# A change to a kernel

A Trainium2 kernel in raw Bass. Each change is traced through the code before it is run; then its result is given, and at the end why.

## The inputs

From the reference program:

~~~python
kernel_name = 'mk_seq_postln_d1_jaxref_r8_83fcb6'
~~~

The reference program's inputs, by name, type and shape:

~~~text
L0_attn_X: float32 [1, 2048, 256]
L0_attn_Wq: float32 [256, 256]
L0_attn_bq: float32 [256]
L0_attn_Wk: float32 [256, 256]
L0_attn_bk: float32 [256]
L0_attn_Wv: float32 [256, 256]
L0_attn_bv: float32 [256]
L0_attn_Wo: float32 [256, 256]
L0_attn_bo: float32 [256]
L0_ffn_w_gate: int8 [256, 1024]
L0_ffn_w_up: int8 [256, 1024]
L0_ffn_w_down: int8 [1024, 256]
L0_ffn_s_gate: float32 [1024]
L0_ffn_s_up: float32 [1024]
L0_ffn_s_down: float32 [256]
~~~

## The kernel

This version passes the check below. Parts that the changes do not touch are left out, as marked.

~~~python
import math
import numpy as np
import concourse.bass as bass
from concourse import mybir
from contextlib import ExitStack
def layer_program(nc, X, Wq, bq, Wk, bk, Wv, bv, Wo, bo, w_gate, w_up, w_down, s_gate, s_up, s_down, out):
    f32, f32r, bf16 = mybir.dt.float32, mybir.dt.float32r, mybir.dt.bfloat16
    i8, i32 = mybir.dt.int8, mybir.dt.int32
    ALU = mybir.AluOpType
    ACT = mybir.ActivationFunctionType
    AXX = mybir.AxisListType.X
    MAX_ACROSS = bass.bass_isa.ReduceOp.max
    P = 128
    S, HID = X.shape[1], X.shape[2]
    NH = 16
    HD = HID // NH
    INTER = s_gate.shape[0]
    KO = HID // P
    TT = S // P
    CW = 512
    CH = S // CW
    TPC = TT // CH
    MT = INTER // P
    HPB = P // HD
    NQ = 4
    QUADS = NH // NQ
    STEPS = CH * QUADS
    UPS = TT
    UW = CW // HD
    SHIFT_ROWS = 2
    PROD = 1 + SHIFT_ROWS
    ROWS = PROD + 3 * HD
    HALF = 64
    VW = HD + 1
    NSLOT = 2
    HALVES = 6
    SCALE = float(HD) ** -0.5
    SAFE = 40.0
    EPS = 1e-5
    POLY = [0.4982859140894164613, 0.35375531691484622205, 0.10783493581371737526, 0.038644725022105762576,
            -0.0003985434765180381617, 0.0018775767000199889862]
    MONIC = [p / POLY[5] for p in POLY[:5]]
    EXP_FACTOR = 2.0 / POLY[5]
    TO_BITS = SCALE * math.log2(math.e) * 2 ** 23
    LOWEST = -126.0 * 2 ** 23
    FRACTION, ONE, EXPONENT, BIAS = 0x007FFFFF, 0x3F800000, 0x7F800000, 0x40000000
    with ExitStack() as ctx:
        arena_at = (nc.sbuf_base + 63) // 64 * 64
        place_at = [arena_at]
        def place(name, shape, dt, at=None):
            size = int(np.prod(shape[1:])) * {f32: 4, f32r: 4, i32: 4, bf16: 2, i8: 1}[dt]
            where = place_at[0] if at is None else at
            if at is None:
                place_at[0] += (size + 63) // 64 * 64
            return nc.alloc_sbuf_tensor_at(name, shape, dt, offset=where)
        def region(size):
            at = place_at[0]
            place_at[0] += size
            return at
        KB = 1024
# ... lines 61 to 71 left out
        sdown_b = place("sdown_b", [P, HID], f32)
# ... lines 73 to 85 left out
        stats = place("stats", [P, TT, 6], f32)
        mean_var = place("mean_var", [P, TT, 2], f32)
        var_eps = place("var_eps", [P, TPC], f32)
        rstd = place("rstd", [P, TT], f32)
        neg_mean = place("neg_mean", [P, TT], f32)
        warm = place("warm", [P, TPC], f32)
        log_factor = place("log_factor", [P, 1], f32)
        minus_half = place("minus_half", [P, TPC], f32)
# ... lines 94 to 96 left out
        x_by = x_tok[:].rearrange("p (j c) n -> p j c n", c=CH)
        at_parts = region(32 * KB)
        k_part = [place(f"k_part{i}", [P, 2, S], f32r, at_parts + 16 * KB * i) for i in range(KO)]
        wd = place("wd", [P, MT, HID], f32r, at_parts + 16 * KB)
        r_tmp = place("r_tmp", [P, TPC, HID], f32, at_parts + 24 * KB)
        out_tmp = place("out_tmp", [P, TPC, HID], f32, at_parts + 28 * KB)
# ... lines 103 to 115 left out
        h_hi = place("h_hi", [P, MT, CW], f32r, at + 16 * KB)
        h_lo = place("h_lo", [P, MT, CW], f32r, at + 32 * KB)
# ... lines 118 to 127 left out
        at_dram = nc.dram_tensor("at_dram", [CH, HD, NH, VW, UW], f32).ap()
        ps = ctx.enter_context(nc.psum_tensor("ps", [P, 8, CW], f32))
        ACC = 6
        def sem(name):
            return ctx.enter_context(nc.semaphore(name))
# ... lines 133 to 190 left out
        ln1_sum = sem("ln1_sum")
# ... lines 192 to 197 left out
        yt_ready = sem("yt_ready")
        gate_up_psum = sem("gate_up_psum")
        gate_up_free = sem("gate_up_free")
        silu_done = sem("silu_done")
        h_hi_ready = sem("h_hi_ready")
        h_ready = sem("h_ready")
        down_psum = sem("down_psum")
        down_free = sem("down_free")
        ln2_sum = sem("ln2_sum")
        ln2_stat = sem("ln2_stat")
        ln2_gate = sem("ln2_gate")
        ln2_aggr = sem("ln2_aggr")
        ln2_var = sem("ln2_var")
        ln2_rstd = sem("ln2_rstd")
        ln2_ready = sem("ln2_ready")
        tail_sum = sem("tail_sum")
        tail_mean = sem("tail_mean")
        tail_scaled = sem("tail_scaled")
        stored = sem("stored")
        block = ctx.enter_context(nc.Block())
        x_view = X.rearrange("a (j d c u) n -> (a j) d u c n", d=CH, c=CH, u=UW)
        out_view = out.rearrange("a (j d c u) n -> (a c) d u j n", d=CH, c=CH, u=UW)
        FFN_BANK = 7
        SCALE_AT, WO_AT, TURN_AT = 7, 10, 13
        LAST = CH - 1
        QK = [(c, k) for c in range(CH) for k in (0, 2, 1, 3)]
        NQK = len(QK)
        QK_BANKS = 4
        X_BANK = 6
        WARM_BANK, WARM_BEFORE, WARM_BEHIND = 5, 24, 8
        V_BANK = [4, 5, 2, 3, 4, 5, 7, 6]
        NORM_BANK = [6, 7, 0, 1]
        LAST_SQUARES = NQK - 4
        QUERY = 16 * 2 * NQ
        SHIFT = 16 * NQ
        def loaded(s):
            return QUERY + (s // 2) * (QUERY + SHIFT)
        def keys_of(quad):
            return 16 * 2 * NQ * 2 if quad == 0 else 16 * (2 * NQ + 2)
        def poly_tiles(s):
            if s < 2:
                return []
            if s > QUADS and s % QUADS == 1:
                return [10]
            if s > QUADS and s % QUADS == 2:
                return [4, 10]
            return [2, 7, 12]
        def value_order(s):
            behind = {2: 6, 4: 8, 7: 11, 10: 15, 12: 15}
            late = {behind[kt]: kt for kt in poly_tiles(s)}
            others = [kt for kt in range(UPS) if kt not in poly_tiles(s)]
            return [late[i] if i in late else others.pop(0) for i in range(UPS)]
        ORDER = [value_order(s) for s in range(STEPS)]
        BY_POLY = [2 * (UPS * s + kt) for s in range(STEPS) for kt in poly_tiles(s)]
        POLY_NO = {g: n for n, g in enumerate(BY_POLY)}
        BY_ACT = [g for g in range(2 * UPS * STEPS) if g not in POLY_NO]
        ACT_NO = {g: n for n, g in enumerate(BY_ACT)}
        def products_of(g):
            s, kt = g // 2 // UPS, g // 2 % UPS
            return UPS * s + (kt if g % 2 else ORDER[s].index(kt)) + 1
        def part_of(c, k, part):
            if k < 2:
                return qy[:, c, k, part, :]
            return k_part[k - 2][:, part, c * CW:(c + 1) * CW]
        @block.sync
        def _(sp):
            def load_weight(i, w):
                sp.dma_start(w_raw[:, i, :].rearrange("p (k n) -> p k n", k=KO),
                             w.rearrange("(k p) n -> p k n", p=P)).then_inc(w_loaded[i], 16)
            def load_x(j):
                for d in range(CH):
                    sp.dma_start(x_tok[UW * d:UW * (d + 1), TPC * j:TPC * (j + 1), :], x_view[j, d]
                                 ).then_inc(x_loaded[j], 16)
# ... lines 271 to 313 left out
            def load_queries(s, slot, done):
                for hh in range(NQ):
                    load_q(s, slot, hh, done)
            def load_shift(s, slot, done):
                for hh in range(NQ):
                    at, row = HALF * (hh % 2) + 1, NQ * s + hh
                    sp.dma_start(q_slot[slot].bitcast(f32)[at:at + SHIFT_ROWS, hh // 2, :],
                                 shift.bitcast(f32)[row:row + 1, :, :]).then_inc(done, 16)
            def move_out(s):
                c = s // QUADS
                for hh in range(NQ):
                    sp.dma_start(at_dram[c, :, NQ * (s % QUADS) + hh, :, :].rearrange("r d u -> d r u"),
                                 attn_q[s % 2][32 * hh:32 * hh + VW, :, :]).then_inc(at_put[s % 2], 16)
            def move_in(c):
                for i in range(2):
                    sp.wait_ge(at_put[i], 16 * NQ * (QUADS // 2) * (c + 1))
                if c:
                    sp.wait_ge(wo_psum, 2 * c)
                for ko in range(KO):
                    sp.dma_start(at32[:, ko, :, :], at_dram[c, HPB * ko:HPB * (ko + 1), :, :, :]
                                 .rearrange("r h d u -> (r h) d u")).then_inc(at_moved, 16)
# ... lines 335 to 374 left out
                if s % QUADS == QUADS - 1:
                    move_in(s // QUADS)
            for c in range(LAST):
                sp.wait_ge(ln2_ready, c + 1)
                for d in range(CH):
                    sp.dma_start(out_view[c, d], out_tmp[UW * d:UW * (d + 1), :, :]).then_inc(stored, 16)
            for b in range(2):
                sp.wait_ge(ln2_ready, LAST + b + 1)
                sp.wait_ge(tail_scaled, b + 1)
                for d in range(2):
                    sp.dma_start(out_view[LAST, d, :, 2 * b:2 * b + 2, :], out_tmp[UW * d:UW * (d + 1), 2 * b:2 * b + 2, :]
                                 ).then_inc(stored, 16)
            sp.wait_ge(stored, 16 * CH * (LAST + 2))
        @block.gpsimd
        def _(pool):
            steps = [0]
            def then(instruction):
                steps[0] += 1
                instruction.then_inc(pool_step, 1)
                pool.wait_ge(pool_step, steps[0])
            then(nc.gpsimd.memset(ident[:], 0.0))
            nc.gpsimd.affine_select(out=ident[:], in_=ident[:], compare_op=ALU.not_equal, fill=1.0, base=0,
                                    pattern=[[-1, P]], channel_multiplier=1).then_inc(consts_ready, 1)
            then(nc.gpsimd.memset(head_sum[:], 1.0))
            then(nc.gpsimd.affine_select(out=head_sum[:], in_=head_sum[:], compare_op=ALU.is_ge, fill=0.0, base=0,
                                         pattern=[[-HD, 32]], channel_multiplier=1))
            nc.gpsimd.affine_select(out=head_sum[:], in_=head_sum[:], compare_op=ALU.is_ge, fill=0.0, base=HD - 1,
                                    pattern=[[HD, 32]], channel_multiplier=-1).then_inc(consts_ready, 1)
            nc.gpsimd.memset(minus_half[:], -0.5).then_inc(warm_ready, 1)
            pool.wait_ge(warm_ready, 1)
            for half in range(2):
                nc.gpsimd.memset(k_stack[0].bitcast(f32)[HALF * half:HALF * half + PROD, :, :], 1.0
                                 ).then_inc(ones_ready, 1)
                pool.wait_ge(ones_ready, half + 1)
            pool.wait_ge(w_ready, 3)
            nc.gpsimd.memset(v_all[:, :, :, HD:VW], 1.0).then_inc(v_ones, 1)
            for n in range(LAST_SQUARES):
                c, k = QK[n]
                part = part_of(c, k, 0).bitcast(f32)
                pool.wait_ge(hi_ready, n + 1)
                nc.gpsimd.tensor_tensor(squares[:, k, c * CW:(c + 1) * CW], part, part, ALU.mult
                                        ).then_inc(squares_pool, 1)
            pool.wait_ge(norms_ready, 3)
            nc.gpsimd.partition_all_reduce(norm_all[:], norm_qk[:], P, MAX_ACROSS).then_inc(norms_reduced, 1)
            pool.wait_ge(bo_loaded, 16)
            pool.wait_ge(xt_ready, 2 * CH)
            for t in range(0, TT, 2):
                nc.gpsimd.tensor_tensor(x_tok[:, t:t + 2, :], x_tok[:, t:t + 2, :],
                                        bo_b[:].unsqueeze(1).to_broadcast([P, 2, HID]), ALU.add
                                        ).then_inc(bo_added, 1)
            def ln1_power(c):
                pool.wait_ge(ln1_var, c + 1)
                nc.gpsimd.tensor_tensor(rstd[:, TPC * c:TPC * (c + 1)], var_eps[:], minus_half[:], ALU.pow
                                        ).then_inc(ln1_rstd, 1)
            pool.wait_ge(late_loaded, 16 * 3)
            for c in range(LAST):
                ln1_power(c)
            pool.wait_ge(scores_ready, 2 * UPS * (STEPS - QUADS + 1))
            nc.gpsimd.tensor_copy(wg[:], gate8[:].bitcast(i8)).then_inc(ffn_w_ready, 1)
            nc.gpsimd.tensor_copy(wu[:], up8[:].bitcast(i8)).then_inc(ffn_w_ready, 1)
            pool.wait_ge(poly_done, len(BY_POLY))
            nc.gpsimd.tensor_copy(wd[:], down8[:].bitcast(i8)).then_inc(ffn_w_ready, 1)
            ln1_power(LAST)
            for c in range(LAST):
                pool.wait_ge(ln2_var, c + 1)
                nc.gpsimd.tensor_tensor(rstd[:, 0:TPC], var_eps[:], minus_half[:], ALU.pow).then_inc(ln2_rstd, 1)
            pool.wait_ge(down_free, 2 * LAST + 1)
            nc.gpsimd.tensor_tensor(r_tmp[:, 0:2, :], r_tmp[:, 0:2, :], x_by[:, 0:2, LAST, :], ALU.add
                                    ).then_inc(tail_sum, 1)
            for b in range(2):
                pool.wait_ge(ln2_var, LAST + b + 1)
                nc.gpsimd.tensor_tensor(rstd[:, 2 * b:2 * b + 2], var_eps[:, 2 * b:2 * b + 2],
                                        minus_half[:, 0:2], ALU.pow).then_inc(ln2_rstd, 1)
        @block.scalar
        def _(act):
            act.dma_start(w_raw[:, 0, :].rearrange("p (k n) -> p k n", k=KO),
                          Wq.rearrange("(k p) n -> p k n", p=P)).then_inc(w_loaded[0], 16)
            for d in range(2, CH):
                act.dma_start(x_tok[UW * d:UW * (d + 1), 0:TPC, :], x_view[0, d]).then_inc(x_loaded[0], 16)
            act.dma_start(bq_c[:], bq.rearrange("(k p) -> p k", p=P),
                          allow_slow_non_contiguous=True).then_inc(bias_loaded, 16)
            act.dma_start(bk_c[:], bk.rearrange("(k p) -> p k", p=P),
                          allow_slow_non_contiguous=True).then_inc(bias_loaded, 16)
            act.wait_ge(warm_ready, 1)
            nc.scalar.activation(warm[:], minus_half[:], ACT.Exp).then_inc(warm_ready, 1)
            def hi_of_w(i):
                act.wait_ge(w_loaded[i], 16)
                nc.scalar.copy(w_hi[:, i, :, :], w_raw[:, i, :].rearrange("p (k n) -> p k n", k=KO)
                               ).then_inc(w_hi_ready, 1)
            def hi_of_x(c):
                for ko in range(KO):
                    t = KO * c + ko
                    act.wait_ge(xt_psum, t + 1)
                    nc.scalar.copy(xt_hi[:, ko, c * CW:(c + 1) * CW], ps[:, X_BANK + ko, :]
                                   ).then_inc(xt_hi_ready, 1)
# ... lines 470 to 473 left out
            for n, (c, k) in enumerate(QK):
                b_c = bq_c if k < 2 else bk_c
                if n == 0:
                    act.wait_ge(bias_loaded, 16 * 2)
                act.wait_ge(proj_psum, n + 1)
                nc.scalar.activation(part_of(c, k, 0), ps[:, n % QK_BANKS, :], ACT.Identity,
                                     bias=b_c[:, k % 2:k % 2 + 1]).then_inc(hi_ready, 1)
                if n >= LAST_SQUARES:
                    act.wait_ge(hi_ready, n + 1)
                    nc.scalar.activation(squares[:, k, c * CW:(c + 1) * CW], part_of(c, k, 0).bitcast(f32), ACT.Square
                                         ).then_inc(squares_act, 1)
                if n % 4 == 1 and c + 1 < CH:
                    hi_of_x(c + 1)
            act.wait_ge(v_psum, TT // 2)
            act.wait_ge(factor_ready, 1)
            waited = 0
            for n, g in enumerate(BY_ACT):
                ring = g % 3
                act.wait_ge(scores_ready, g + 1)
                if n >= HALVES and products_of(BY_ACT[n - HALVES]) > waited:
                    waited = products_of(BY_ACT[n - HALVES])
                    act.wait_ge(pv_done, waited)
                nc.scalar.activation(
                    probs[:, n % HALVES, :, :].rearrange("p a b -> p (a b)"),
                    ps[:, 2 * ring:2 * ring + 2, :].rearrange("p a b -> p (a b)"),
                    ACT.Exp, bias=log_factor[:], scale=SCALE).then_inc(exp_done, 1)
            act.wait_ge(warm_ready, 2)
            nc.scalar.activation(warm[:], minus_half[:], ACT.Silu)
            act.wait_ge(scales_loaded, 16 * 3)
            def h_high(u):
                act.wait_ge(gate_up_free, u + 1)
                nc.scalar.copy(h_hi[:, u % MT, :], h32[:, u % 2, :]).then_inc(h_hi_ready, 1)
            for u in range(CH * MT):
                act.wait_ge(gate_up_psum, u + 1)
                if u >= 2:
                    act.wait_ge(gate_up_free, u - 1)
                nc.scalar.activation(sg[:, u % 2, :], ps[:, u % 2, :], ACT.Silu, scale=sgate_c[:, u % MT:u % MT + 1]
                                     ).then_inc(silu_done, 1)
                if u % MT:
                    h_high(u - 1)
                if u % MT == MT - 1:
                    h_high(u)
            act.wait_ge(stored, 16 * CH * LAST)
            for b in range(2):
                i = 2 * b
                act.wait_ge(tail_mean, b + 1)
                nc.scalar.activation(out_tmp[:, i, :], r_tmp[:, i, :], ACT.Identity, scale=rstd[:, i:i + 1],
                                     bias=neg_mean[:, i:i + 1]).then_inc(tail_scaled, 1)
                act.wait_ge(ln2_ready, LAST + b + 1)
                act.wait_ge(tail_scaled, b + 1)
                for d in range(2, CH):
                    act.dma_start(out_view[LAST, d, :, i:i + 2, :], out_tmp[UW * d:UW * (d + 1), i:i + 2, :]
                                  ).then_inc(stored, 16)
        @block.vector
        def _(dve):
            steps = [0]
            def then(instruction):
                steps[0] += 1
                instruction.then_inc(dve_step, 1)
                dve.wait_ge(dve_step, steps[0])
# ... lines 534 to 539 left out
            def lo_of_w(i):
                dve.wait_ge(w_hi_ready, i + 1)
                nc.vector.tensor_tensor(w_lo[:, i, :, :], w_raw[:, i, :].rearrange("p (k n) -> p k n", k=KO),
                                        w_hi[:, i, :, :].bitcast(f32), ALU.subtract).then_inc(w_ready, 1)
            def lo_of_x(c):
                for ko in range(KO):
                    dve.wait_ge(xt_hi_ready, KO * c + ko + 1)
                    nc.vector.tensor_tensor(xt_lo[:, ko, c * CW:(c + 1) * CW], ps[:, X_BANK + ko, :],
                                            xt_hi[:, ko, c * CW:(c + 1) * CW].bitcast(f32), ALU.subtract
                                            ).then_inc(xt_ready, 1)
# ... lines 550 to 567 left out
            def save_v(p):
                dve.wait_ge(v_psum, p + 1)
                nc.vector.tensor_tensor(
                    v_all[:, 2 * p:2 * p + 2, :, 0:HD],
                    ps[:, V_BANK[p], :].rearrange("p (t h d) -> p t h d", t=2, d=HD),
                    bv_b[:].rearrange("p (h d) -> p h d", d=HD).unsqueeze(1).to_broadcast([P, 2, NH, HD]),
                    ALU.add).then_inc(v_ready, 1)
# ... lines 575 to 582 left out
            def write_bound(slot):
                for half in range(2):
                    row = q_slot[slot][HALF * half:HALF * half + 1, :, :]
                    nc.vector.tensor_scalar(row, row.bitcast(f32), bound_neg[HALF * half:HALF * half + 1, 0:1], None,
                                            ALU.add).then_inc(bound_ready, 1)
# ... lines 588 to 595 left out
            with dve.If(need_exact > 0):
# ... lines 597 to 608 left out
                turned = ps[0:HALF, 0, :]
                nc.vector.tensor_scalar(shift[:, 0, :], turned, -1.0, None, ALU.mult).then_inc(gen_split, 1)
                dve.wait_ge(gen_split, 1)
                nc.vector.scalar_tensor_tensor(shift_rest[:], turned, -1.0, shift[:, 0, :].bitcast(f32), ALU.mult,
                                               ALU.subtract).then_inc(gen_split, 1)
                dve.wait_ge(gen_split, 2)
                nc.vector.tensor_copy(shift[:, 1, :], shift_rest[:]).then_inc(gen_split, 1)
            def save_attn(s):
                dve.wait_ge(pv_done, UPS * (s + 1))
                if s >= 2:
                    dve.wait_ge(at_put[s % 2], 16 * NQ * (s // 2))
                nc.vector.tensor_copy(attn_q[s % 2][:], ps[:, ACC, :].rearrange("p (u r) -> p r u", r=HD)
                                      ).then_inc(attn_saved, 1)
            def scale_attn(c):
                dve.wait_ge(at_moved, 16 * KO * (c + 1))
                nc.vector.reciprocal(den[:], at32[:, :, HD, :]).then_inc(den_ready, 1)
                dve.wait_ge(den_ready, c + 1)
                nc.vector.tensor_tensor(at32[:, :, 0:HD, :], at32[:, :, 0:HD, :],
                                        den[:].unsqueeze(2).to_broadcast([P, KO, HD, UW]), ALU.mult
                                        ).then_inc(attn_scaled, 1)
            def ln1_add(c, b):
                bank = FFN_BANK if c < LAST else 6 + b
                dve.wait_ge(wo_psum, 2 * c + b + 1)
                nc.vector.tensor_tensor(x_by[:, 2 * b:2 * b + 2, c, :], x_by[:, 2 * b:2 * b + 2, c, :],
                                        ps[:, bank, :].rearrange("p (a b) -> p a b", a=2), ALU.add
                                        ).then_inc(ln1_sum, 1)
            def ln1_stats(c):
                for j in range(TPC):
                    dve.wait_ge(ln1_sum, 2 * c + j // 2 + 1)
                    last = nc.vector.bn_stats(stats[:, TPC * c + j, :], x_by[:, j, c, :])
                then(last)
                for t in range(TPC * c, TPC * (c + 1)):
                    last = nc.vector.bn_aggr(mean_var[:, t, :], stats[:, t, :])
                then(last)
                if c:
                    dve.wait_ge(ln1_rstd, c)
                nc.vector.tensor_scalar(var_eps[:], mean_var[:, TPC * c:TPC * (c + 1), 1], EPS, None, ALU.add
                                        ).then_inc(ln1_var, 1)
            def ln1_scale(c):
                dve.wait_ge(ln1_rstd, c + 1)
                for j in range(TPC):
                    t = TPC * c + j
                    nc.vector.tensor_scalar(x_by[:, j, c, :], x_by[:, j, c, :], mean_var[:, t, 0:1], rstd[:, t:t + 1],
                                            ALU.subtract, ALU.mult).then_inc(ln1_ready, 1)
            def ln1_parts(c, ko):
                bank = FFN_BANK if c < LAST else 6 + ko
                dve.wait_ge(yt_psum, KO * c + ko + 1)
                nc.vector.tensor_copy(qy[:, c, ko, 0, :], ps[:, bank, :]).then_inc(yt_hi_ready, 1)
                dve.wait_ge(yt_hi_ready, KO * c + ko + 1)
                nc.vector.tensor_tensor(qy[:, c, ko, 1, :], ps[:, bank, :], qy[:, c, ko, 0, :].bitcast(f32), ALU.subtract
                                        ).then_inc(yt_ready, 1)
            def exponentials(n):
                g = BY_POLY[n]
# ... lines 662 to 707 left out
                        ln1_parts(c, 1)
            save_attn(STEPS - 1)
            dve.wait_ge(scales_loaded, 16 * 3)
            def ln2_step(c, step):
                if step == 0:
                    for b in range(2):
                        dve.wait_ge(down_psum, c * TPC + 2 * b + 2)
                        nc.vector.tensor_tensor(r_tmp[:, 2 * b:2 * b + 2, :], ps[:, 4 + 2 * b:6 + 2 * b, 0:HID],
                                                sdown_b[:].unsqueeze(1).to_broadcast([P, 2, HID]), ALU.mult
                                                ).then_inc(down_free, 1)
                elif step == 1:
                    dve.wait_ge(down_free, 2 * c + 2)
                    nc.vector.tensor_tensor(r_tmp[:], r_tmp[:], x_by[:, :, c, :], ALU.add).then_inc(ln2_sum, 1)
                elif step == 2:
                    dve.wait_ge(ln2_sum, c + 1)
                    for i in range(TPC):
                        last = nc.vector.bn_stats(stats[:, i, :], r_tmp[:, i, :])
                    last.then_inc(ln2_stat, 1)
                elif step == 3:
                    dve.wait_ge(ln2_stat, c + 1)
                    for i in range(TPC):
                        last = nc.vector.bn_aggr(mean_var[:, i, :], stats[:, i, :])
                    last.then_inc(ln2_aggr, 1)
                    dve.wait_ge(ln2_aggr, c + 1)
                    nc.vector.tensor_scalar(var_eps[:], mean_var[:, 0:TPC, 1], EPS, None, ALU.add
                                            ).then_inc(ln2_var, 1)
                else:
                    dve.wait_ge(ln2_rstd, c + 1)
                    if c:
                        dve.wait_ge(stored, 16 * CH * c)
                    for i in range(TPC):
                        last = nc.vector.tensor_scalar(out_tmp[:, i, :], r_tmp[:, i, :], mean_var[:, i, 0:1],
                                                       rstd[:, i:i + 1], ALU.subtract, ALU.mult)
                    last.then_inc(ln2_ready, 1)
            def h_low(u):
                dve.wait_ge(h_hi_ready, u + 1)
                nc.vector.tensor_tensor(h_lo[:, u % MT, :], h32[:, u % 2, :], h_hi[:, u % MT, :].bitcast(f32),
                                        ALU.subtract).then_inc(h_ready, 1)
            for c in range(CH):
                for m in range(MT):
                    u = c * MT + m
                    if c and m < 5:
                        ln2_step(c - 1, m)
                    dve.wait_ge(silu_done, u + 1)
                    if u >= 2:
                        dve.wait_ge(h_ready, u - 1)
                    nc.vector.scalar_tensor_tensor(h32[:, u % 2, :], ps[:, 2 + u % 2, :], sup_c[:, m:m + 1],
                                                   sg[:, u % 2, :], ALU.mult, ALU.mult).then_inc(gate_up_free, 1)
                    if m:
                        h_low(u - 1)
                    if m == MT - 1:
                        h_low(u)
                    if u == SCALE_AT:
                        scale_attn(LAST)
                    if u == WO_AT - 1:
                        ln1_add(LAST, 0)
                        ln1_add(LAST, 1)
                        ln1_stats(LAST)
                    if u == WO_AT:
                        ln1_scale(LAST)
                    if u == TURN_AT - 1:
                        ln1_parts(LAST, 0)
                        ln1_parts(LAST, 1)
            def tail_scale_down(b):
                dve.wait_ge(down_psum, LAST * TPC + 2 * b + 2)
                nc.vector.tensor_tensor(r_tmp[:, 2 * b:2 * b + 2, :], ps[:, 4 + 2 * b:6 + 2 * b, 0:HID],
                                        sdown_b[:].unsqueeze(1).to_broadcast([P, 2, HID]), ALU.mult
                                        ).then_inc(down_free, 1)
            def tail_stats(b):
                for i in range(2 * b, 2 * b + 2):
                    last = nc.vector.bn_stats(stats[:, i, :], r_tmp[:, i, :])
                last.then_inc(ln2_stat, 1)
                dve.wait_ge(ln2_stat, LAST + b + 1)
                for i in range(2 * b, 2 * b + 2):
                    last = nc.vector.bn_aggr(mean_var[:, i, :], stats[:, i, :])
                last.then_inc(ln2_aggr, 1)
                dve.wait_ge(ln2_aggr, LAST + b + 1)
                nc.vector.tensor_scalar(var_eps[:, 2 * b:2 * b + 2], mean_var[:, 2 * b:2 * b + 2, 1], EPS, None,
                                        ALU.add).then_inc(ln2_var, 1)
            tail_scale_down(0)
            tail_scale_down(1)
            dve.wait_ge(down_free, 2 * CH)
            nc.vector.tensor_tensor(r_tmp[:, 2:4, :], r_tmp[:, 2:4, :], x_by[:, 2:4, LAST, :], ALU.add
                                    ).then_inc(ln2_sum, 1)
            dve.wait_ge(tail_sum, 1)
            tail_stats(0)
            dve.wait_ge(ln2_sum, CH)
            tail_stats(1)
            dve.wait_ge(stored, 16 * CH * LAST)
            for b in range(2):
                i = 2 * b
                dve.wait_ge(ln2_rstd, LAST + b + 1)
                nc.vector.scalar_tensor_tensor(neg_mean[:, i:i + 1], mean_var[:, i, 0:1], -1.0, rstd[:, i:i + 1],
                                               ALU.mult, ALU.mult).then_inc(tail_mean, 1)
                nc.vector.tensor_scalar(out_tmp[:, i + 1, :], r_tmp[:, i + 1, :], mean_var[:, i + 1, 0:1],
                                        rstd[:, i + 1:i + 2], ALU.subtract, ALU.mult).then_inc(ln2_ready, 1)
        @block.tensor
        def _(pe):
            def keep_busy(count):
                for _ in range(count):
                    nc.tensor.transpose(ps[:, WARM_BANK, 0:P], ident[:], ident[:])
# ... lines 809 to 821 left out
            keep_busy(WARM_BEHIND)
            def products(dst, hi_w, lo_w, hi_x, lo_x, first=False):
                terms = [(w, x, ko) for w, x in ((hi_w, hi_x), (hi_w, lo_x), (lo_w, hi_x)) for ko in range(KO)]
                for n, (w, x, ko) in enumerate(terms):
# ... lines 826 to 955 left out
                                            prob, start=(kt == 0), stop=(kt == TT - 1))
                last.then_inc(pv_done, 1)
            def project_out(c, b):
                bank = FFN_BANK if c < LAST else 6 + b
                if b == 0:
                    pe.wait_ge(attn_scaled, c + 1)
                if c == 0 and b == 0:
                    pe.wait_ge(w_loaded[3], 16)
                if b == 0 and c == LAST:
                    pe.wait_ge(down_free, 2)
                if b == 0 and c:
                    pe.wait_ge(yt_ready, KO * c)
                if b == 1 and c < LAST:
                    pe.wait_ge(ln1_sum, 2 * c + 1)
                for half in range(2):
                    j = 2 * b + half
                    for ko in range(KO):
                        last = nc.tensor.matmul(ps[:, bank, half * HID:(half + 1) * HID],
                                                at32[:, ko, CH * j:CH * (j + 1), :].rearrange("p d u -> p (d u)"),
                                                wo[:, ko, :], start=(ko == 0), stop=(ko == KO - 1))
                last.then_inc(wo_psum, 1)
            def turn_y(c, ko):
                bank = FFN_BANK if c < LAST else 6 + ko
                if ko == 0:
                    pe.wait_ge(ln1_ready, TPC * (c + 1))
                elif c < LAST:
                    pe.wait_ge(yt_ready, KO * c + 1)
                for j in range(TPC):
                    last = nc.tensor.transpose(ps[:, bank, j * P:(j + 1) * P], x_by[:, j, c, ko * P:(ko + 1) * P],
                                               ident[:])
                last.then_inc(yt_psum, 1)
            UNITS = UPS * STEPS
# ... lines 988 to 1001 left out
            def down(u):
                c, m = u // MT, u % MT
                pe.wait_ge(h_ready, u + 1)
                if u == 0:
                    pe.wait_ge(ffn_w_ready, 3)
                    pe.wait_ge(attn_saved, STEPS)
                if m == 0 and c == 1:
                    pe.wait_ge(yt_ready, KO * CH)
                if m == 0 and c >= 2:
                    pe.wait_ge(down_free, 2 * c)
                for i in range(TPC):
                    for j, h in enumerate((h_hi, h_lo)):
                        last = nc.tensor.matmul(ps[:, 4 + i, 0:HID], h[:, m, i * P:(i + 1) * P], wd[:, m, :],
                                                start=(m == 0 and j == 0), stop=(m == MT - 1 and j == 1))
                    if m == MT - 1:
                        last.then_inc(down_psum, 1)
            for u in range(CH * MT):
                c, m = u // MT, u % MT
                if u == WO_AT:
                    project_out(LAST, 0)
                    project_out(LAST, 1)
                if u == TURN_AT:
                    turn_y(LAST, 0)
                    turn_y(LAST, 1)
                if m == 0 and c < LAST:
                    pe.wait_ge(yt_ready, KO * (c + 1))
                if u >= 2:
                    pe.wait_ge(gate_up_free, u - 1)
                for w, bank in ((wg, u % 2), (wu, 2 + u % 2)):
                    for ko in range(KO):
                        for part in range(2):
                            last = nc.tensor.matmul(ps[:, bank, :], w[:, ko, m * P:(m + 1) * P], qy[:, c, ko, part, :],
                                                    start=(ko == 0 and part == 0), stop=(ko == KO - 1 and part == 1))
                last.then_inc(gate_up_psum, 1)
                if m == MT - 1:
                    for b in range(c * MT, (c + 1) * MT):
                        down(b)
_INS = ['L0_attn_X', 'L0_attn_Wq', 'L0_attn_bq', 'L0_attn_Wk', 'L0_attn_bk', 'L0_attn_Wv', 'L0_attn_bv', 'L0_attn_Wo',
        'L0_attn_bo', 'L0_ffn_w_gate', 'L0_ffn_w_up', 'L0_ffn_w_down', 'L0_ffn_s_gate', 'L0_ffn_s_up', 'L0_ffn_s_down']
def kernel(**inputs):
    import concourse.bacc as _bacc
    from concourse.bass_utils import run_bass_kernel_spmd as _run
    nc = _bacc.Bacc("TRN2", target_bir_lowering=False, num_devices=1)
    arrays, args = {}, []
    for name in _INS:
        a = np.ascontiguousarray(inputs[name])
        if a.dtype == np.int8:
            a = a.view(np.int32)
        arrays[f"in_{name}"] = a
        args.append(nc.dram_tensor(f"in_{name}", a.shape, mybir.dt.from_np(a.dtype), kind="ExternalInput").ap())
    shape = np.shape(inputs['L0_attn_X'])
    args.append(nc.dram_tensor("out_0", shape, mybir.dt.float32, kind="ExternalOutput").ap())
    layer_program(nc, *args)
    r = _run(nc, [arrays], core_ids=[0])
    return r.results[0]["out_0"]
~~~

## The check

Each version is built for the chip and then run in the instruction-level simulator with its race detector on. The run must end, and the outputs must be finite and agree with the reference within bounds. A version can fail by a data race, a semaphore race, a deadlock, NaN or inf, wrong values, a read of memory that it has not written, or a refusal by the build. The simulator fills memory that was never written with NaN and refuses most reads of bytes that still belong to an earlier tile.

## Change 1, to the kernel above

~~~diff
--- before.py
+++ after.py
@@ -210,16 +210,21 @@
         ln2_var = sem("ln2_var")
         ln2_rstd = sem("ln2_rstd")
         ln2_ready = sem("ln2_ready")
+        tail_scaled = sem("tail_scaled")
         tail_sum = sem("tail_sum")
-        tail_mean = sem("tail_mean")
-        tail_scaled = sem("tail_scaled")
+        tail_stat = sem("tail_stat")
+        tail_aggr = sem("tail_aggr")
+        tail_var = sem("tail_var")
+        tail_rstd = sem("tail_rstd")
+        tail_ready = sem("tail_ready")
         stored = sem("stored")
         block = ctx.enter_context(nc.Block())
         x_view = X.rearrange("a (j d c u) n -> (a j) d u c n", d=CH, c=CH, u=UW)
         out_view = out.rearrange("a (j d c u) n -> (a c) d u j n", d=CH, c=CH, u=UW)
         FFN_BANK = 7
-        SCALE_AT, WO_AT, TURN_AT = 7, 10, 13
         LAST = CH - 1
+        def late_bank(c, i, first):
+            return FFN_BANK if c < LAST else first + 2 * i
         QK = [(c, k) for c in range(CH) for k in (0, 2, 1, 3)]
         NQK = len(QK)
         QK_BANKS = 4
@@ -375,16 +380,14 @@
                 if s % QUADS == QUADS - 1:
                     move_in(s // QUADS)
             for c in range(LAST):
-                sp.wait_ge(ln2_ready, c + 1)
+                sp.wait_ge(ln2_ready, 2 * c + 2)
                 for d in range(CH):
                     sp.dma_start(out_view[c, d], out_tmp[UW * d:UW * (d + 1), :, :]).then_inc(stored, 16)
-            for b in range(2):
-                sp.wait_ge(ln2_ready, LAST + b + 1)
-                sp.wait_ge(tail_scaled, b + 1)
+            for i in range(TPC):
+                sp.wait_ge(tail_ready, i + 1)
                 for d in range(2):
-                    sp.dma_start(out_view[LAST, d, :, 2 * b:2 * b + 2, :], out_tmp[UW * d:UW * (d + 1), 2 * b:2 * b + 2, :]
-                                 ).then_inc(stored, 16)
-            sp.wait_ge(stored, 16 * CH * (LAST + 2))
+                    sp.dma_start(out_view[LAST, d, :, i, :], out_tmp[UW * d:UW * (d + 1), i, :]).then_inc(stored, 16)
+            sp.wait_ge(stored, 16 * CH * (LAST + TPC))
         @block.gpsimd
         def _(pool):
             steps = [0]
@@ -434,17 +437,17 @@
             nc.gpsimd.tensor_copy(wu[:], up8[:].bitcast(i8)).then_inc(ffn_w_ready, 1)
             pool.wait_ge(poly_done, len(BY_POLY))
             nc.gpsimd.tensor_copy(wd[:], down8[:].bitcast(i8)).then_inc(ffn_w_ready, 1)
-            ln1_power(LAST)
             for c in range(LAST):
+                pool.wait_ge(down_free, 2 * c + 2)
+                nc.gpsimd.tensor_tensor(r_tmp[:], r_tmp[:], x_by[:, :, c, :], ALU.add).then_inc(ln2_sum, 1)
                 pool.wait_ge(ln2_var, c + 1)
                 nc.gpsimd.tensor_tensor(rstd[:, 0:TPC], var_eps[:], minus_half[:], ALU.pow).then_inc(ln2_rstd, 1)
-            pool.wait_ge(down_free, 2 * LAST + 1)
-            nc.gpsimd.tensor_tensor(r_tmp[:, 0:2, :], r_tmp[:, 0:2, :], x_by[:, 0:2, LAST, :], ALU.add
-                                    ).then_inc(tail_sum, 1)
-            for b in range(2):
-                pool.wait_ge(ln2_var, LAST + b + 1)
-                nc.gpsimd.tensor_tensor(rstd[:, 2 * b:2 * b + 2], var_eps[:, 2 * b:2 * b + 2],
-                                        minus_half[:, 0:2], ALU.pow).then_inc(ln2_rstd, 1)
+                if c == 0:
+                    ln1_power(LAST)
+            for i in range(TPC):
+                pool.wait_ge(tail_var, i + 1)
+                nc.gpsimd.tensor_tensor(rstd[:, i:i + 1], var_eps[:, i:i + 1], minus_half[:, 0:1], ALU.pow
+                                        ).then_inc(tail_rstd, 1)
         @block.scalar
         def _(act):
             act.dma_start(w_raw[:, 0, :].rearrange("p (k n) -> p k n", k=KO),
@@ -513,17 +516,10 @@
                     h_high(u - 1)
                 if u % MT == MT - 1:
                     h_high(u)
-            act.wait_ge(stored, 16 * CH * LAST)
-            for b in range(2):
-                i = 2 * b
-                act.wait_ge(tail_mean, b + 1)
-                nc.scalar.activation(out_tmp[:, i, :], r_tmp[:, i, :], ACT.Identity, scale=rstd[:, i:i + 1],
-                                     bias=neg_mean[:, i:i + 1]).then_inc(tail_scaled, 1)
-                act.wait_ge(ln2_ready, LAST + b + 1)
-                act.wait_ge(tail_scaled, b + 1)
+            for i in range(TPC):
+                act.wait_ge(tail_ready, i + 1)
                 for d in range(2, CH):
-                    act.dma_start(out_view[LAST, d, :, i:i + 2, :], out_tmp[UW * d:UW * (d + 1), i:i + 2, :]
-                                  ).then_inc(stored, 16)
+                    act.dma_start(out_view[LAST, d, :, i, :], out_tmp[UW * d:UW * (d + 1), i, :]).then_inc(stored, 16)
         @block.vector
         def _(dve):
             steps = [0]
@@ -627,7 +623,7 @@
                                         den[:].unsqueeze(2).to_broadcast([P, KO, HD, UW]), ALU.mult
                                         ).then_inc(attn_scaled, 1)
             def ln1_add(c, b):
-                bank = FFN_BANK if c < LAST else 6 + b
+                bank = late_bank(c, b, 1)
                 dve.wait_ge(wo_psum, 2 * c + b + 1)
                 nc.vector.tensor_tensor(x_by[:, 2 * b:2 * b + 2, c, :], x_by[:, 2 * b:2 * b + 2, c, :],
                                         ps[:, bank, :].rearrange("p (a b) -> p a b", a=2), ALU.add
@@ -651,7 +647,7 @@
                     nc.vector.tensor_scalar(x_by[:, j, c, :], x_by[:, j, c, :], mean_var[:, t, 0:1], rstd[:, t:t + 1],
                                             ALU.subtract, ALU.mult).then_inc(ln1_ready, 1)
             def ln1_parts(c, ko):
-                bank = FFN_BANK if c < LAST else 6 + ko
+                bank = late_bank(c, ko, 0)
                 dve.wait_ge(yt_psum, KO * c + ko + 1)
                 nc.vector.tensor_copy(qy[:, c, ko, 0, :], ps[:, bank, :]).then_inc(yt_hi_ready, 1)
                 dve.wait_ge(yt_hi_ready, KO * c + ko + 1)
@@ -708,37 +704,32 @@
                         ln1_parts(c, 1)
             save_attn(STEPS - 1)
             dve.wait_ge(scales_loaded, 16 * 3)
-            def ln2_step(c, step):
-                if step == 0:
-                    for b in range(2):
-                        dve.wait_ge(down_psum, c * TPC + 2 * b + 2)
-                        nc.vector.tensor_tensor(r_tmp[:, 2 * b:2 * b + 2, :], ps[:, 4 + 2 * b:6 + 2 * b, 0:HID],
-                                                sdown_b[:].unsqueeze(1).to_broadcast([P, 2, HID]), ALU.mult
-                                                ).then_inc(down_free, 1)
-                elif step == 1:
-                    dve.wait_ge(down_free, 2 * c + 2)
-                    nc.vector.tensor_tensor(r_tmp[:], r_tmp[:], x_by[:, :, c, :], ALU.add).then_inc(ln2_sum, 1)
-                elif step == 2:
-                    dve.wait_ge(ln2_sum, c + 1)
-                    for i in range(TPC):
-                        last = nc.vector.bn_stats(stats[:, i, :], r_tmp[:, i, :])
-                    last.then_inc(ln2_stat, 1)
-                elif step == 3:
-                    dve.wait_ge(ln2_stat, c + 1)
-                    for i in range(TPC):
-                        last = nc.vector.bn_aggr(mean_var[:, i, :], stats[:, i, :])
-                    last.then_inc(ln2_aggr, 1)
-                    dve.wait_ge(ln2_aggr, c + 1)
-                    nc.vector.tensor_scalar(var_eps[:], mean_var[:, 0:TPC, 1], EPS, None, ALU.add
-                                            ).then_inc(ln2_var, 1)
-                else:
-                    dve.wait_ge(ln2_rstd, c + 1)
-                    if c:
-                        dve.wait_ge(stored, 16 * CH * c)
-                    for i in range(TPC):
-                        last = nc.vector.tensor_scalar(out_tmp[:, i, :], r_tmp[:, i, :], mean_var[:, i, 0:1],
-                                                       rstd[:, i:i + 1], ALU.subtract, ALU.mult)
-                    last.then_inc(ln2_ready, 1)
+            def scale_down(c):
+                for b in range(2):
+                    dve.wait_ge(down_psum, c * TPC + 2 * b + 2)
+                    nc.vector.tensor_tensor(r_tmp[:, 2 * b:2 * b + 2, :], ps[:, 4 + 2 * b:6 + 2 * b, 0:HID],
+                                            sdown_b[:].unsqueeze(1).to_broadcast([P, 2, HID]), ALU.mult
+                                            ).then_inc(down_free, 1)
+            def ln2_stats(c, b):
+                dve.wait_ge(ln2_sum, c + 1)
+                for i in range(2 * b, 2 * b + 2):
+                    last = nc.vector.bn_stats(stats[:, i, :], r_tmp[:, i, :])
+                last.then_inc(ln2_stat, 1)
+            def ln2_variance(c):
+                dve.wait_ge(ln2_stat, 2 * c + 2)
+                for i in range(TPC):
+                    last = nc.vector.bn_aggr(mean_var[:, i, :], stats[:, i, :])
+                last.then_inc(ln2_aggr, 1)
+                dve.wait_ge(ln2_aggr, c + 1)
+                nc.vector.tensor_scalar(var_eps[:], mean_var[:, 0:TPC, 1], EPS, None, ALU.add).then_inc(ln2_var, 1)
+            def ln2_scale(c, b):
+                dve.wait_ge(ln2_rstd, c + 1)
+                if c and b == 0:
+                    dve.wait_ge(stored, 16 * CH * c)
+                for i in range(2 * b, 2 * b + 2):
+                    last = nc.vector.tensor_scalar(out_tmp[:, i, :], r_tmp[:, i, :], mean_var[:, i, 0:1],
+                                                   rstd[:, i:i + 1], ALU.subtract, ALU.mult)
+                last.then_inc(ln2_ready, 1)
             def h_low(u):
                 dve.wait_ge(h_hi_ready, u + 1)
                 nc.vector.tensor_tensor(h_lo[:, u % MT, :], h32[:, u % 2, :], h_hi[:, u % MT, :].bitcast(f32),
@@ -746,8 +737,11 @@
             for c in range(CH):
                 for m in range(MT):
                     u = c * MT + m
-                    if c and m < 5:
-                        ln2_step(c - 1, m)
+                    if c and m == 0:
+                        scale_down(c - 1)
+                    if c == 1 and m == 0:
+                        ln1_add(LAST, 0)
+                        ln1_add(LAST, 1)
                     dve.wait_ge(silu_done, u + 1)
                     if u >= 2:
                         dve.wait_ge(h_ready, u - 1)
@@ -757,50 +751,44 @@
                         h_low(u - 1)
                     if m == MT - 1:
                         h_low(u)
-                    if u == SCALE_AT:
-                        scale_attn(LAST)
-                    if u == WO_AT - 1:
-                        ln1_add(LAST, 0)
-                        ln1_add(LAST, 1)
-                        ln1_stats(LAST)
-                    if u == WO_AT:
-                        ln1_scale(LAST)
-                    if u == TURN_AT - 1:
-                        ln1_parts(LAST, 0)
-                        ln1_parts(LAST, 1)
-            def tail_scale_down(b):
-                dve.wait_ge(down_psum, LAST * TPC + 2 * b + 2)
-                nc.vector.tensor_tensor(r_tmp[:, 2 * b:2 * b + 2, :], ps[:, 4 + 2 * b:6 + 2 * b, 0:HID],
-                                        sdown_b[:].unsqueeze(1).to_broadcast([P, 2, HID]), ALU.mult
-                                        ).then_inc(down_free, 1)
-            def tail_stats(b):
-                for i in range(2 * b, 2 * b + 2):
-                    last = nc.vector.bn_stats(stats[:, i, :], r_tmp[:, i, :])
-                last.then_inc(ln2_stat, 1)
-                dve.wait_ge(ln2_stat, LAST + b + 1)
-                for i in range(2 * b, 2 * b + 2):
-                    last = nc.vector.bn_aggr(mean_var[:, i, :], stats[:, i, :])
-                last.then_inc(ln2_aggr, 1)
-                dve.wait_ge(ln2_aggr, LAST + b + 1)
-                nc.vector.tensor_scalar(var_eps[:, 2 * b:2 * b + 2], mean_var[:, 2 * b:2 * b + 2, 1], EPS, None,
-                                        ALU.add).then_inc(ln2_var, 1)
-            tail_scale_down(0)
-            tail_scale_down(1)
-            dve.wait_ge(down_free, 2 * CH)
-            nc.vector.tensor_tensor(r_tmp[:, 2:4, :], r_tmp[:, 2:4, :], x_by[:, 2:4, LAST, :], ALU.add
-                                    ).then_inc(ln2_sum, 1)
-            dve.wait_ge(tail_sum, 1)
+                    if c and m in (2, 3):
+                        ln2_stats(c - 1, m - 2)
+                    if c and m == 4:
+                        ln2_variance(c - 1)
+                    if c and m in (5, 6):
+                        ln2_scale(c - 1, m - 5)
+                if c == 0:
+                    scale_attn(LAST)
+                if c == 1:
+                    ln1_stats(LAST)
+                    ln1_scale(LAST)
+                if c == 2:
+                    ln1_parts(LAST, 0)
+                    ln1_parts(LAST, 1)
+            def tail_stats(i):
+                dve.wait_ge(down_psum, LAST * TPC + i + 1)
+                nc.vector.tensor_tensor(r_tmp[:, i, :], ps[:, 4 + i, 0:HID], sdown_b[:], ALU.mult
+                                        ).then_inc(tail_scaled, 1)
+                dve.wait_ge(tail_scaled, i + 1)
+                nc.vector.tensor_tensor(r_tmp[:, i, :], r_tmp[:, i, :], x_by[:, i, LAST, :], ALU.add
+                                        ).then_inc(tail_sum, 1)
+                dve.wait_ge(tail_sum, i + 1)
+                nc.vector.bn_stats(stats[:, i, :], r_tmp[:, i, :]).then_inc(tail_stat, 1)
+                dve.wait_ge(tail_stat, i + 1)
+                nc.vector.bn_aggr(mean_var[:, i, :], stats[:, i, :]).then_inc(tail_aggr, 1)
+                dve.wait_ge(tail_aggr, i + 1)
+                nc.vector.tensor_scalar(var_eps[:, i:i + 1], mean_var[:, i, 1:2], EPS, None, ALU.add
+                                        ).then_inc(tail_var, 1)
+            def tail_norm(i):
+                dve.wait_ge(tail_rstd, i + 1)
+                nc.vector.tensor_scalar(out_tmp[:, i, :], r_tmp[:, i, :], mean_var[:, i, 0:1], rstd[:, i:i + 1],
+                                        ALU.subtract, ALU.mult).then_inc(tail_ready, 1)
             tail_stats(0)
-            dve.wait_ge(ln2_sum, CH)
-            tail_stats(1)
             dve.wait_ge(stored, 16 * CH * LAST)
-            for b in range(2):
-                i = 2 * b
-                dve.wait_ge(ln2_rstd, LAST + b + 1)
-                nc.vector.scalar_tensor_tensor(neg_mean[:, i:i + 1], mean_var[:, i, 0:1], -1.0, rstd[:, i:i + 1],
-                                               ALU.mult, ALU.mult).then_inc(tail_mean, 1)
-                nc.vector.tensor_scalar(out_tmp[:, i + 1, :], r_tmp[:, i + 1, :], mean_var[:, i + 1, 0:1],
-                                        rstd[:, i + 1:i + 2], ALU.subtract, ALU.mult).then_inc(ln2_ready, 1)
+            for i in range(1, TPC):
+                tail_stats(i)
+                tail_norm(i - 1)
+            tail_norm(TPC - 1)
         @block.tensor
         def _(pe):
             def keep_busy(count):
@@ -956,13 +944,13 @@
                                             prob, start=(kt == 0), stop=(kt == TT - 1))
                 last.then_inc(pv_done, 1)
             def project_out(c, b):
-                bank = FFN_BANK if c < LAST else 6 + b
+                bank = late_bank(c, b, 1)
                 if b == 0:
                     pe.wait_ge(attn_scaled, c + 1)
                 if c == 0 and b == 0:
                     pe.wait_ge(w_loaded[3], 16)
                 if b == 0 and c == LAST:
-                    pe.wait_ge(down_free, 2)
+                    pe.wait_ge(gate_up_free, MT)
                 if b == 0 and c:
                     pe.wait_ge(yt_ready, KO * c)
                 if b == 1 and c < LAST:
@@ -975,9 +963,11 @@
                                                 wo[:, ko, :], start=(ko == 0), stop=(ko == KO - 1))
                 last.then_inc(wo_psum, 1)
             def turn_y(c, ko):
-                bank = FFN_BANK if c < LAST else 6 + ko
+                bank = late_bank(c, ko, 0)
                 if ko == 0:
                     pe.wait_ge(ln1_ready, TPC * (c + 1))
+                if ko == 0 and c == LAST:
+                    pe.wait_ge(gate_up_free, 3 * MT - 1)
                 elif c < LAST:
                     pe.wait_ge(yt_ready, KO * c + 1)
                 for j in range(TPC):
@@ -1005,24 +995,26 @@
                 if u == 0:
                     pe.wait_ge(ffn_w_ready, 3)
                     pe.wait_ge(attn_saved, STEPS)
-                if m == 0 and c == 1:
-                    pe.wait_ge(yt_ready, KO * CH)
-                if m == 0 and c >= 2:
+                if m == 0 and c:
                     pe.wait_ge(down_free, 2 * c)
                 for i in range(TPC):
-                    for j, h in enumerate((h_hi, h_lo)):
-                        last = nc.tensor.matmul(ps[:, 4 + i, 0:HID], h[:, m, i * P:(i + 1) * P], wd[:, m, :],
-                                                start=(m == 0 and j == 0), stop=(m == MT - 1 and j == 1))
+                    last = down_tile(m, i)
                     if m == MT - 1:
                         last.then_inc(down_psum, 1)
+            def down_tile(m, i):
+                for j, h in enumerate((h_hi, h_lo)):
+                    last = nc.tensor.matmul(ps[:, 4 + i, 0:HID], h[:, m, i * P:(i + 1) * P], wd[:, m, :],
+                                            start=(m == 0 and j == 0), stop=(m == MT - 1 and j == 1))
+                return last
             for u in range(CH * MT):
                 c, m = u // MT, u % MT
-                if u == WO_AT:
+                if u == MT:
                     project_out(LAST, 0)
                     project_out(LAST, 1)
-                if u == TURN_AT:
-                    turn_y(LAST, 0)
-                    turn_y(LAST, 1)
+                if u == MT + 1:
+                    pe.wait_ge(ln1_sum, 2 * CH)
+                if m == 0 and c == LAST:
+                    pe.wait_ge(yt_ready, KO * CH)
                 if m == 0 and c < LAST:
                     pe.wait_ge(yt_ready, KO * (c + 1))
                 if u >= 2:
@@ -1033,9 +1025,18 @@
                             last = nc.tensor.matmul(ps[:, bank, :], w[:, ko, m * P:(m + 1) * P], qy[:, c, ko, part, :],
                                                     start=(ko == 0 and part == 0), stop=(ko == KO - 1 and part == 1))
                 last.then_inc(gate_up_psum, 1)
-                if m == MT - 1:
+                if m == MT - 1 and c == LAST - 1:
+                    turn_y(LAST, 0)
+                    turn_y(LAST, 1)
+                if m == MT - 1 and c < LAST:
                     for b in range(c * MT, (c + 1) * MT):
                         down(b)
+            pe.wait_ge(h_ready, CH * MT)
+            pe.wait_ge(down_free, 2 * LAST)
+            for i in range(TPC):
+                for m in range(MT):
+                    last = down_tile(m, i)
+                last.then_inc(down_psum, 1)
 _INS = ['L0_attn_X', 'L0_attn_Wq', 'L0_attn_bq', 'L0_attn_Wk', 'L0_attn_bk', 'L0_attn_Wv', 'L0_attn_bv', 'L0_attn_Wo',
         'L0_attn_bo', 'L0_ffn_w_gate', 'L0_ffn_w_up', 'L0_ffn_w_down', 'L0_ffn_s_gate', 'L0_ffn_s_up', 'L0_ffn_s_down']
 def kernel(**inputs):
~~~

### Trace

1. The hunks in order.
   - Semaphores: `tail_mean` goes; `tail_stat`, `tail_aggr`, `tail_var`, `tail_rstd` and `tail_ready` come. `SCALE_AT, WO_AT, TURN_AT` go, and `late_bank` comes.
   - Sync: chunk stores wait `ln2_ready` at `2 * c + 2`; the tail stores go one `i` at a time.
   - GpSimd: takes over the `r_tmp` add, places `ln1_power(LAST)` after c=0, and does the tail powers by column.
   - Scalar: the tail normalisation goes, leaving DMAs behind `tail_ready`.
   - Vector: `late_bank` in `ln1_add` and `ln1_parts`; `ln2_step` is split into four functions; the late LN1 work moves to chunk edges; the tail is rewritten.
   - Tensor: `project_out` bank and wait change; `turn_y` bank and condition chain change; `down`, `down_tile`, the unit loop and a final down pass change.

2. Sizes. HID = 256 follows from two 128-wide halves (KO=2), so HD=16 and UW=32. The partition layout needs CH·UW=128, so CH=4 and LAST=3. TPC = 4, since `r_tmp` has 4 KB for [4,256] fp32. `h_hi` has 16 KB up to `h_lo`, so MT=8 fits [8,512] fp32. Four small semaphores net are added; the full count cannot be formed from the printed lines.

3. Banks for the late projection. `late_bank(3, b, 1)` gives 1 and 3. PE reaches `project_out(LAST, 0)` at u=8 and waits `gate_up_free` at 8. That count comes from the vector product of u=7, which itself waited for `silu_done` at 8, so banks 1 and 3 have been read. Unit 8 writes banks 0 and 2. Unit 9 would write 1 and 3, and `pe.wait_ge(ln1_sum, 2 * CH)` precedes it, so both `ln1_add` reads are complete by then.

4. Does the vector queue reach `ln1_add(LAST, ...)` without a cycle? After the c=0 units it runs `scale_attn(LAST)`, then `scale_down(0)` waiting `down_psum` at 4. PE issued down(0..7) before u=8, so that count arrives. `ln1_add` then waits `wo_psum` 7 and 8, whose producers need `attn_scaled` 4, already issued. No cycle stands here.

5. `var_eps` and `rstd` sharing. `ln2_variance(0)` writes `var_eps` at u=12; GpSimd turns it into `rstd[:, 0:4]`. `ln1_stats(LAST)` overwrites `var_eps` after c=1, and `ln2_scale(0, 0)` before it waited `ln2_rstd` at 1, so the read is finished. `ln1_power(LAST)` writes columns 12..15, disjoint from 0..3. GpSimd order (c=0 power, LN1 power, c=1 add) matches the vector's order of signals.

6. The `turn_y` hunk, as the code now reads:
   `if ko == 0: pe.wait_ge(ln1_ready, TPC * (c + 1))`
   `if ko == 0 and c == LAST: pe.wait_ge(gate_up_free, 3 * MT - 1)`
   `elif c < LAST: pe.wait_ge(yt_ready, KO * c + 1)`.
   Formerly the `elif` hung on `if ko == 0`, so only ko=1 waited on `yt_ready`. Does it now also catch ko=0 in an early chunk? For c=0, ko=0 the second `if` is false, because c is not 3. The `elif` is true. PE therefore waits `yt_ready >= 1` before the transposes of `turn_y(0, 0)`.

7. Who raises `yt_ready`? The only printed increment is in `ln1_parts`, on the subtraction that writes `qy[:, c, ko, 1, :]`. Its first trip `ln1_parts(0, 0)` begins with `dve.wait_ge(yt_psum, KO * c + ko + 1)`, that is `yt_psum >= 1`. `yt_psum` is raised by `last.then_inc(yt_psum, 1)` at the end of `turn_y`. With c=0, ko=0 that instruction lies behind the new wait on the same queue. PE holds for 1 on `yt_ready`, vector holds for 1 on `yt_psum`, and both stay at 0.

8. Could unseen lines break that ring? The early calls of `turn_y` are among the omitted lines, but the printed feed-forward loop waits `yt_ready` at `KO * (c + 1)` for u=0, and `project_out(1, 0)` waits it at 2, so chunk 0 must pass through these two functions. Calling ko=1 first would not help: it also waits `yt_ready >= 1`. A middle trip, c=1, ko=0, would wait for 3 with only 2 possible from chunk 0, the same ring again. The last, c=3, ko=0, takes the `gate_up_free` branch and has no such wait. The extra increment that would be needed has no purpose in the old protocol: the FFN counts 2, 4 and 6 match exactly one increment per (c, ko).

9. The remaining `turn_y(LAST)` placement. Banks are 0 and 2 after unit 23, which writes 1 and 3; `gate_up_free` at 23 covers unit 22's reads. Unit 24 waits `yt_ready` at 8, and `ln1_parts` runs on the vector queue at the end of c=2. By itself this late work is ordered.

10. Down pass and tail. `down` for c=1 waits `down_free` at 2, and the final pass waits 6, supplied by `scale_down(2)` at u=24. In the final pass each bank 4+i holds one accumulation at a time, started at m=0, j=0. `tail_stats(i)` waits `down_psum` at 12+i+1, chains each step through its own semaphore, and `tail_norm` waits `tail_rstd`. `out_tmp` is overwritten only after `stored` reaches 192. Stores total 12 + 16 DMAs, so 448 = 16·4·7 matches the final wait.

11. GpSimd's add reads `r_tmp` after `down_free` at 2c+2, and `ln2_stats` waits `ln2_sum` at c+1 before reading. The next `scale_down` comes later on the vector queue, after that wait, so GpSimd's add has finished with the buffer. The chunk store waits 2, 4, 6 on `ln2_ready`, one increment per half.

12. Weighing. The late work, the tail and the banks are ordered as printed. The early-chunk `turn_y(0, 0)` wait is certain on every schedule and falls before any of the moved feed-forward code. PE cannot pass it, vector stalls in `ln1_parts(0, 0)`, and the other engines pile up behind them. No wrong data is needed to meet it first. The forecast is a deadlock in attention's interleaved chunk-0 work.

Verdict before the run: it deadlocks (chance of passing: 2 in 100).

### Result

The version deadlocked.

~~~text
DeadlockException: Deadlock detected!
simulate(): machine quiescent with 36 timeline(s) still parked — deadlock:
  core 0 I-1333: parked on SemWait { wait: SyncWait { sync_type: semaphore, id: 151, ant_name: Some("scores_ready"), wait_mode: sem_ge_imm, wait_value: Some(197), wait_reg: None }, receive_overhead_ns: 8 }
  core 0 I-2769: parked on SemWait { wait: SyncWait { sync_type: semaphore, id: 174, ant_name: Some("yt_psum"), wait_mode: sem_ge_imm, wait_value: Some(1), wait_reg: None }, receive_overhead_ns: 7 }
  core 0 I-505: parked on SemWait { wait: SyncWait { sync_type: semaphore, id: 151, ant_name: Some("scores_ready"), wait_mode: sem_ge_imm, wait_value: Some(224), wait_reg: None }, receive_overhead_ns: 0 }
  core 0 I-5591: parked on SemWait { wait: SyncWait { sync_type: semaphore, id: 176, ant_name: Some("yt_ready"), wait_mode: sem_ge_imm, wait_value: Some(1), wait_reg: None }, receive_overhead_ns: 29 }
[cut]
~~~

## Trying a fix

Steps 6 and 7 found it: I-2769 is vector's `yt_psum` wait for 1, I-5591 is PE's `yt_ready` wait for 1. The repair can hang the `elif` on `if ko == 0` again and keep the new `gate_up_free` wait inside that branch.

~~~diff
--- before.py
+++ after.py
@@ -967,6 +967,6 @@
                 if ko == 0:
                     pe.wait_ge(ln1_ready, TPC * (c + 1))
-                if ko == 0 and c == LAST:
-                    pe.wait_ge(gate_up_free, 3 * MT - 1)
+                    if c == LAST:
+                        pe.wait_ge(gate_up_free, 3 * MT - 1)
                 elif c < LAST:
                     pe.wait_ge(yt_ready, KO * c + 1)
~~~

`turn_y(0, 0)` now waits only `ln1_ready`, so `yt_psum` reaches 1 and the ring opens; ko=1 keeps its `yt_ready` wait, and the last chunk keeps `gate_up_free` at 23. The patch adds no count. The risk is a fault in the moved feed-forward work, which never ran: banks 1 and 3, the shared `var_eps`, or the tail. Recounting those waits shows no gap, so a pass is likely. Chance of passing: 90 in 100.

The patched version passed the check.

The run confirms that the ring is gone and that the late projection, banks and tail hold together in the simulator; the patched version was not run on a chip. The patch cures the fault: the last chunk keeps its `gate_up_free` wait, the other calls have their former waits back, and no overlap or part of the change is given up. No hunk was tested alone.

## Why change 1 failed

Python pairs an `elif` with the nearest preceding `if` of the same indentation, so an `if` put between the two takes it over. Before the change, `elif c < LAST:` belonged to `if ko == 0:`, and that kept ko=0 away from a count that only the end of `ln1_parts` for the same chunk can complete. The rule comes from the language and the code. A chip would be expected to hang too: an unsatisfiable set of semaphore waits is what the Trainium skill's page on debugging hangs names first. The failing version was not run on a chip.

The trace in hindsight. Step 6 decided it, by reading which `if` owns the `elif`, and step 7 closed the ring; both hold. Step 8 reasons about calls of `turn_y` in lines left out; the parked waits for 1 settle that the chunk 0 call is reached. The failing run did not reach the late work and the tail of steps 3, 4, 5 and 9 to 11; the patched version keeps those lines and passes in the simulator.

To carry over. When a guarded wait is inserted between an `if` and its `elif`, evaluate the new chain for every (c, ko) case, and check that each wait now taken has a producer that does not itself depend on the instructions behind it.
